# A change to a kernel

A Trainium2 kernel in raw Bass. Each change is traced through the code before it is run; then its result is given, and at the end why.

## The inputs

From the reference program:

~~~python
kernel_name = 'mk_dlrm_tower_d1_rec_r8_5f7763'
~~~

The reference program's inputs, by name, type and shape:

~~~text
r_dense: float32 [512, 128]
ids: int32 [512, 26]
tbl_0: float32 [125000, 128]
tbl_1: float32 [12500, 128]
tbl_2: float32 [1000, 128]
tbl_3: float32 [12500, 128]
tbl_4: float32 [1000, 128]
tbl_5: float32 [12500, 128]
tbl_6: float32 [12500, 128]
tbl_7: float32 [12500, 128]
tbl_8: float32 [1000, 128]
tbl_9: float32 [1000, 128]
tbl_10: float32 [12500, 128]
tbl_11: float32 [12500, 128]
tbl_12: float32 [12500, 128]
tbl_13: float32 [12500, 128]
tbl_14: float32 [1000, 128]
tbl_15: float32 [1000, 128]
tbl_16: float32 [1250, 128]
tbl_17: float32 [1250, 128]
tbl_18: float32 [1250, 128]
tbl_19: float32 [1000, 128]
tbl_20: float32 [1000, 128]
tbl_21: float32 [1250, 128]
tbl_22: float32 [1000, 128]
tbl_23: float32 [1000, 128]
tbl_24: float32 [1000, 128]
tbl_25: float32 [1000, 128]
W_top1: float32 [479, 512]
b_top1: float32 [512]
W_top2: float32 [512, 256]
b_top2: float32 [256]
W_top3: float32 [256, 1]
~~~

## The kernel

This version passes the check below.

~~~python
import concourse.bass as bass
from concourse import mybir
from contextlib import ExitStack
BATCH = 512
TABLES = 26
DIM = 128
VECTORS = TABLES + 1
HIDDEN1, HIDDEN2 = 512, 256
PAIRS = VECTORS * (VECTORS - 1) // 2
TILE = 128
TILES = BATCH // TILE
QUADS = 4
QUAD = 32
GROUPS = TILE // QUADS
HALF = GROUPS // 2
HALF_CYCLE = (VECTORS - 1) // 2
FOLDED = HALF_CYCLE + 1
SLABS = -(-FOLDED // QUADS)
K1 = SLABS + 1
CHUNKS1, CHUNKS2 = HIDDEN1 // 128, HIDDEN2 // 128
ROWS = [125000, 12500, 1000, 12500, 1000, 12500, 12500, 12500, 1000, 1000, 12500, 12500, 12500, 12500,
        1000, 1000, 1250, 1250, 1250, 1000, 1000, 1250, 1000, 1000, 1000, 1000]
LOOKUPS = 7
LOOKED_UP = [f for f in range(TABLES) if ROWS[f] == min(ROWS)][:LOOKUPS]
GATHERED = [f for f in range(TABLES) if f not in LOOKED_UP]
NG = len(GATHERED)
CHUNKS = 8
TABLE_PARTS = min(ROWS) // CHUNKS
ORDER = [0] + [f + 1 for f in LOOKED_UP + GATHERED]
KEPT = 1 + len(LOOKED_UP)
GROUP = 4
SETS = [list(range(a, min(a + GROUP, NG))) for a in range(0, NG, GROUP)]
ACT_SETS, DVE_SETS = (len(SETS) + 1) // 2, len(SETS) // 2
ID_CUT = GROUP * (len(SETS) // 2)
ID_PARTS = [(0, ID_CUT), (ID_CUT, NG)]
def slab_columns(s):
    return (FOLDED - s + QUADS - 1) // QUADS
def build(nc, dense, ids, lookup_ids, row_ids, tables, w1, w2, b2, w3, keep_low, y):
    fp32, fp32r, i32 = mybir.dt.float32, mybir.dt.float32r, mybir.dt.int32
    ALU = mybir.AluOpType
    ACT = mybir.ActivationFunctionType
    with ExitStack() as ctx:
        def sb(name, shape, dt=fp32):
            return ctx.enter_context(nc.sbuf_tensor(name, shape, dt))
        def ps(name, shape):
            return ctx.enter_context(nc.psum_tensor(name, shape, fp32))
        def sem(name):
            return ctx.enter_context(nc.semaphore(name))
        identity = sb("identity", [128, 128])
        id_part = [sb(f"id_part{h}", [TILE, b - a], i32) for h, (a, b) in enumerate(ID_PARTS)]
        dense_rows = sb("dense_rows", [TILE, TILES, DIM])
        row_ids_sb = sb("row_ids_sb", [TABLE_PARTS, CHUNKS])
        table_sb = [sb(f"table_sb{i}", [TABLE_PARTS, CHUNKS, DIM]) for i in range(LOOKUPS)]
        ids_sb = [sb(f"ids_sb{i}", [TABLE_PARTS, BATCH], i32) for i in range(LOOKUPS)]
        high = [sb(f"high{i}", [TABLE_PARTS, CHUNKS, DIM], fp32r) for i in range(2)]
        low = [sb(f"low{i}", [TABLE_PARTS, CHUNKS, DIM], fp32r) for i in range(2)]
        onehot = [sb(f"onehot{i}", [TABLE_PARTS, CHUNKS, BATCH], fp32r) for i in range(2)]
        rows = sb("rows", [TILE, NG, DIM])
        kept = sb("kept", [DIM, KEPT, BATCH])
        vectors = sb("vectors", [DIM, TILE, VECTORS])
        folded = sb("folded", [128, FOLDED, GROUPS])
        pairs = sb("pairs", [128, SLABS, TILE])
        keep_low_sb = sb("keep_low_sb", [128, FOLDED - 1], i32)
        w1_sb = sb("w1_sb", [128, K1, HIDDEN1])
        w2_sb = sb("w2_sb", [128, CHUNKS1, HIDDEN2])
        b2_sb = sb("b2_sb", [128, CHUNKS2])
        w3_sb = sb("w3_sb", [128, CHUNKS2])
        h1 = sb("h1", [128, CHUNKS1, TILE])
        h2 = sb("h2", [128, CHUNKS2, TILE])
        y_sb = sb("y_sb", [1, BATCH])
        turned = [ps(f"turned{i}", [DIM, GROUP, TILE]) for i in range(2)]
        gram = ps("gram", [128, 2, HALF, 32])
        kept_ps = [ps(f"kept_ps{i}", [DIM, BATCH]) for i in range(2)]
        h1_ps = ps("h1_ps", [128, CHUNKS1, TILE])
        h2_ps = ps("h2_ps", [128, 4, TILE])
        y_ps = h2_ps[0:1, CHUNKS2, :]
        s_ids = [sem(f"s_ids{h}") for h in range(2)]
        s_dense = sem("s_dense")
        s_mask = sem("s_mask")
        s_w1 = sem("s_w1")
        s_w2 = sem("s_w2")
        s_b2 = sem("s_b2")
        s_w3 = sem("s_w3")
        s_out = sem("s_out")
        s_gathered = [sem(f"s_gathered{k}") for k in range(len(SETS))]
        s_identity = sem("s_identity")
        s_pairs_init = sem("s_pairs_init")
        s_gram_zero = sem("s_gram_zero")
        s_row_ids = sem("s_row_ids")
        s_table = [sem(f"s_table{i}") for i in range(LOOKUPS)]
        s_lookup_ids = [sem(f"s_lookup_ids{i}") for i in range(LOOKUPS)]
        s_high = sem("s_high")
        s_low = sem("s_low")
        s_onehot = sem("s_onehot")
        s_kept_ps = sem("s_kept_ps")
        s_kept = sem("s_kept")
        s_turned = sem("s_turned")
        s_vec_act = sem("s_vec_act")
        s_vec_dve = sem("s_vec_dve")
        s_vec_kept = sem("s_vec_kept")
        s_gram = sem("s_gram")
        s_far = sem("s_far")
        s_folded = sem("s_folded")
        s_pairs_act = sem("s_pairs_act")
        s_pairs_dve = sem("s_pairs_dve")
        s_h1_ps = sem("s_h1_ps")
        s_h1 = sem("s_h1")
        s_h2_ps = sem("s_h2_ps")
        s_h2 = sem("s_h2")
        s_y_ps = sem("s_y_ps")
        s_y = sem("s_y")
        block = ctx.enter_context(nc.Block())
        @block.sync
        def _(sp):
            for h, (a, b) in enumerate(ID_PARTS):
                sp.dma_start(id_part[h][:], ids[0, :, a:b]).then_inc(s_ids[h], 16)
            sp.dma_start(row_ids_sb[:], row_ids).then_inc(s_row_ids, 16)
            for i, f in enumerate(LOOKED_UP):
                sp.dma_start(table_sb[i][:], tables[f].rearrange("(p c) d -> p c d", c=CHUNKS)).then_inc(s_table[i], 16)
                sp.dma_start(ids_sb[i][:], lookup_ids[i:i + 1, :].partition_broadcast(TABLE_PARTS)
                             .rearrange("p o b -> p (o b)")).then_inc(s_lookup_ids[i], 16)
            sp.dma_start(keep_low_sb[:], keep_low).then_inc(s_mask, 16)
            sp.dma_start(w1_sb[:], w1).then_inc(s_w1, 16)
            sp.dma_start(w2_sb[:], w2.rearrange("(k p) n -> p k n", p=128)).then_inc(s_w2, 16)
            sp.dma_start(b2_sb[:], b2).then_inc(s_b2, 16)
            sp.dma_start(w3_sb[:], w3).then_inc(s_w3, 16)
            with sp.Fori(1, TILES) as t:
                for h, (a, b) in enumerate(ID_PARTS):
                    sp.wait_ge(s_ids[h], 16)
                    for k, members in enumerate(SETS):
                        if a <= members[0] < b:
                            sp.wait_ge(s_gathered[k], t * (16 * len(members)))
                    sp.dma_start(id_part[h][:], ids[bass.ds(t, 1), :, a:b].rearrange("o p f -> (o p) f"))\
                      .then_inc(s_ids[h], 16)
            sp.wait_ge(s_y, TILES)
            sp.dma_start(y.rearrange("b o -> o b"), y_sb[:]).then_inc(s_out, 16)
            sp.wait_ge(s_out, 16)
        @block.gpsimd
        def _(pool):
            pool.memset(identity[:], 0.0).then_inc(s_identity, 1)
            pool.wait_ge(s_identity, 1)
            pool.affine_select(out=identity[:], in_=identity[:], compare_op=ALU.not_equal, fill=1.0, base=0,
                               pattern=[[-1, 128]], channel_multiplier=1).then_inc(s_identity, 1)
            pool.memset(pairs[:], 0.0).then_inc(s_pairs_init, 1)
            pool.wait_ge(s_pairs_init, 1)
            pool.affine_select(out=pairs[:, 0, :], in_=pairs[:, 0, :], compare_op=ALU.not_equal, fill=1.0,
                               base=-VECTORS, pattern=[[0, TILE]], channel_multiplier=1).then_inc(s_pairs_init, 1)
            def gather_tile(t, first):
                for h, (a, b) in enumerate(ID_PARTS):
                    pool.wait_ge(s_ids[h], t * 16 + 16)
                    for k, members in enumerate(SETS):
                        if not a <= members[0] < b:
                            continue
                        if not first:
                            turned_before = pool.snap(t * len(SETS) + (k + 1 - len(SETS)))
                            pool.wait_ge(s_pairs_init, 2)
                            pool.wait_ge(s_turned, turned_before)
                        for g in members:
                            pool.indirect_dma_start(rows[:, g, :], None, tables[GATHERED[g]],
                                                    bass.IndirectOffsetOnAxis(id_part[h][:, g - a:g - a + 1], 0))\
                                .then_inc(s_gathered[k], 16)
            gather_tile(0, first=True)
            with pool.Fori(1, TILES) as t:
                gather_tile(t, first=False)
        @block.tensor
        def _(pe):
            def turn_set(t, k, first):
                members = SETS[k]
                pe.wait_ge(s_gathered[k], t * (16 * len(members)) + 16 * len(members))
                evacuated, per_tile = (s_vec_dve, DVE_SETS) if k % 2 else (s_vec_act, ACT_SETS)
                if not first or k >= 2:
                    pe.wait_ge(evacuated, t * per_tile + k // 2)
                for i, g in enumerate(members):
                    last = pe.transpose(turned[k % 2][:, i, :], rows[:, g, :], identity[:])
                last.then_inc(s_turned, 1)
            def layer1(t):
                pe.wait_ge(s_pairs_act, t + 1)
                pe.wait_ge(s_pairs_dve, 2 * t + 2)
                for c in range(CHUNKS1):
                    for k in range(SLABS):
                        pe.matmul(h1_ps[:, c, :], w1_sb[:, k, c * 128:c * 128 + 128], pairs[:, k, :],
                                  start=(k == 0), stop=False)
                    last = pe.matmul(h1_ps[:, c, :], w1_sb[:, SLABS, c * 128:c * 128 + 128],
                                     kept[:, 0, bass.ds(t * TILE, TILE)], start=False, stop=True)
                last.then_inc(s_h1_ps, 1)
            def layer2(t):
                pe.wait_ge(s_h1, t + 1)
                for c in range(CHUNKS2):
                    for k in range(CHUNKS1):
                        last = pe.matmul(h2_ps[:, c, :], w2_sb[:, k, c * 128:c * 128 + 128], h1[:, k, :],
                                         start=(k == 0), stop=(k == CHUNKS1 - 1))
                last.then_inc(s_h2_ps, 1)
            def layer3(t):
                pe.wait_ge(s_h2, t + 1)
                for k in range(CHUNKS2):
                    last = pe.matmul(y_ps, w3_sb[:, k:k + 1], h2[:, k, :], start=(k == 0), stop=(k == CHUNKS2 - 1))
                last.then_inc(s_y_ps, 1)
            def gram_tile(t, first):
                pe.wait_ge(s_vec_act, t * ACT_SETS + ACT_SETS)
                pe.wait_ge(s_vec_dve, t * DVE_SETS + DVE_SETS)
                pe.wait_ge(s_vec_kept, t + 1)
                for g in range(GROUPS):
                    if not first and g % HALF == 0:
                        pe.wait_ge(s_folded, 2 * t + (g // HALF - 1))
                    for q in range(QUADS):
                        v = vectors[:, q * GROUPS + g, :]
                        last = pe.matmul(gram[q * QUAD:q * QUAD + VECTORS, g // HALF, g % HALF, 0:VECTORS], v, v,
                                         start=True, stop=True)
                    if g % HALF == HALF - 1:
                        last.then_inc(s_gram, 1)
            pe.wait_ge(s_identity, 2)
            pe.wait_ge(s_dense, 16)
            for j in range(TILES):
                last = pe.transpose(kept_ps[0][:, j * TILE:j * TILE + TILE], dense_rows[:, j, :], identity[:])
            last.then_inc(s_kept_ps, 1)
            def look_up(i):
                pe.wait_ge(s_high, i + 1)
                pe.wait_ge(s_low, i + 1)
                if i >= 1:
                    pe.wait_ge(s_kept, i)
                out = kept_ps[(i + 1) % 2]
                for c in range(CHUNKS):
                    pe.wait_ge(s_onehot, CHUNKS * i + c + 1)
                    pe.matmul(out[:], high[i % 2][:, c, :], onehot[i % 2][:, c, :], start=(c == 0), stop=False)
                    last = pe.matmul(out[:], low[i % 2][:, c, :], onehot[i % 2][:, c, :],
                                     start=False, stop=(c == CHUNKS - 1))
                last.then_inc(s_kept_ps, 1)
            look_up(0)
            for i in range(1, LOOKUPS):
                look_up(i)
                if i - 1 < len(SETS):
                    turn_set(0, i - 1, first=True)
            for k in range(LOOKUPS - 1, len(SETS)):
                turn_set(0, k, first=True)
            pe.wait_ge(s_gram_zero, 1)
            gram_tile(0, first=True)
            pe.wait_ge(s_w1, 16)
            pe.wait_ge(s_w2, 16)
            pe.wait_ge(s_w3, 16)
            with pe.Fori(1, TILES) as t:
                turn_set(t, 0, first=False)
                turn_set(t, 1, first=False)
                layer1(t - 1)
                turn_set(t, 2, first=False)
                layer2(t - 1)
                turn_set(t, 3, first=False)
                layer3(t - 1)
                for k in range(4, len(SETS)):
                    turn_set(t, k, first=False)
                gram_tile(t, first=False)
            layer1(TILES - 1)
            layer2(TILES - 1)
            layer3(TILES - 1)
        def set_columns(k):
            a = KEPT + SETS[k][0]
            return vectors[:, :, a:a + len(SETS[k])].rearrange("p b v -> p v b")
        def move(copy, s, q, h):
            n, a = slab_columns(s), h * HALF
            return copy(pairs[s * QUAD:s * QUAD + VECTORS, 0:n, q * GROUPS + a:q * GROUPS + a + HALF],
                        folded[q * QUAD:q * QUAD + VECTORS, s:FOLDED:QUADS, a:a + HALF])
        ACT_MOVES = [(s, q) for s in range(QUADS) for q in (0, 1)]
        DVE_MOVES = [(s, q) for s in range(QUADS) for q in (2, 3)]
        @block.scalar
        def _(act):
            act.dma_start(dense_rows[:], dense.rearrange("(j p) d -> p j d", p=TILE)).then_inc(s_dense, 16)
            def take_set(t, k):
                act.wait_ge(s_turned, t * len(SETS) + k + 1)
                act.copy(set_columns(k), turned[0][:, 0:len(SETS[k]), :]).then_inc(s_vec_act, 1)
            def take_kept(t, first):
                if not first:
                    act.wait_ge(s_gram, 2 * t)
                act.copy(vectors[:, :, 0:KEPT].rearrange("p b v -> p v b"),
                         kept[:, :, bass.ds(t * TILE, TILE)]).then_inc(s_vec_kept, 1)
            def move_pairs(t, first):
                if not first:
                    act.wait_ge(s_h1_ps, t)
                for h in range(2):
                    act.wait_ge(s_folded, 2 * t + (h + 1))
                    for s, q in ACT_MOVES:
                        last = move(act.copy, s, q, h)
                last.then_inc(s_pairs_act, 1)
            def relu1(t):
                act.wait_ge(s_h1_ps, t + 1)
                act.activation(h1[:], h1_ps[:], ACT.Relu).then_inc(s_h1, 1)
            def relu2(t):
                act.wait_ge(s_h2_ps, t + 1)
                for c in range(CHUNKS2):
                    last = act.activation(h2[:, c, :], h2_ps[:, c, :], ACT.Relu, bias=b2_sb[:, c:c + 1])
                last.then_inc(s_h2, 1)
            def split_high(i):
                act.wait_ge(s_table[i], 16)
                if i >= 2:
                    act.wait_ge(s_kept_ps, i)
                act.copy(high[i % 2][:], table_sb[i][:]).then_inc(s_high, 1)
            def keep(v):
                act.wait_ge(s_kept_ps, v + 1)
                act.copy(kept[:, v, :], kept_ps[v % 2][:]).then_inc(s_kept, 1)
            split_high(0)
            split_high(1)
            keep(0)
            keep(1)
            for i in range(2, LOOKUPS):
                split_high(i)
                keep(i)
                if i % 2 == 0 and i - 2 < len(SETS):
                    take_set(0, i - 2)
            keep(LOOKUPS)
            for k in range((LOOKUPS - 1) // 2 * 2, len(SETS), 2):
                take_set(0, k)
            act.wait_ge(s_kept, KEPT)
            take_kept(0, first=True)
            act.wait_ge(s_pairs_init, 2)
            move_pairs(0, first=True)
            act.wait_ge(s_b2, 16)
            with act.Fori(1, TILES) as t:
                take_kept(t, first=False)
                take_set(t, 0)
                relu1(t - 1)
                take_set(t, 2)
                relu2(t - 1)
                for k in range(4, len(SETS), 2):
                    take_set(t, k)
                move_pairs(t, first=False)
            relu1(TILES - 1)
            relu2(TILES - 1)
        @block.vector
        def _(dve):
            dve.memset(gram[:], 0.0).then_inc(s_gram_zero, 1)
            def take_set(t, k):
                dve.wait_ge(s_turned, t * len(SETS) + k + 1)
                dve.tensor_copy(set_columns(k), turned[1][:, 0:len(SETS[k]), :]).then_inc(s_vec_dve, 1)
            def fold(t, h, first):
                dve.wait_ge(s_gram, 2 * t + (h + 1))
                if not first:
                    dve.wait_ge(s_pairs_act, t)
                half = folded[:, :, h * HALF:h * HALF + HALF]
                columns = gram[:, h].rearrange("p g c -> p c g")
                dve.tensor_copy(half, columns[:, HALF_CYCLE:VECTORS]).then_inc(s_far, 1)
                dve.wait_ge(s_mask, 16)
                dve.wait_ge(s_far, 2 * t + (h + 1))
                dve.copy_predicated(half[:, 0:HALF_CYCLE],
                                    keep_low_sb[:].unsqueeze(2).to_broadcast([128, HALF_CYCLE, HALF]),
                                    columns[:, 0:HALF_CYCLE]).then_inc(s_folded, 1)
            def move_pairs(t, h, first):
                dve.wait_ge(s_folded, 2 * t + (h + 1))
                if not first:
                    dve.wait_ge(s_h1_ps, t)
                for s, q in DVE_MOVES:
                    last = move(dve.tensor_copy, s, q, h)
                last.then_inc(s_pairs_dve, 1)
            def take_y(t):
                dve.wait_ge(s_y_ps, t + 1)
                dve.tensor_copy(y_sb[:, bass.ds(t * TILE, TILE)], y_ps).then_inc(s_y, 1)
            def split_low(i):
                dve.wait_ge(s_high, i + 1)
                if i >= 2:
                    dve.wait_ge(s_kept_ps, i)
                dve.tensor_tensor(low[i % 2][:], table_sb[i][:], high[i % 2][:].bitcast(fp32), ALU.subtract)\
                   .then_inc(s_low, 1)
            def one_hot(i):
                dve.wait_ge(s_lookup_ids[i], 16)
                for c in range(CHUNKS):
                    dve.tensor_scalar(onehot[i % 2][:, c, :], ids_sb[i][:], row_ids_sb[:, c:c + 1], None,
                                      ALU.is_equal).then_inc(s_onehot, 1)
            dve.wait_ge(s_row_ids, 16)
            for i in range(LOOKUPS):
                split_low(i)
                one_hot(i)
                if i % 2 == 0 and 0 < i <= len(SETS):
                    take_set(0, i - 1)
            for k in range((LOOKUPS - 1) // 2 * 2 + 1, len(SETS), 2):
                take_set(0, k)
            dve.wait_ge(s_pairs_init, 2)
            for h in range(2):
                fold(0, h, first=True)
                move_pairs(0, h, first=True)
            with dve.Fori(1, TILES) as t:
                take_set(t, 1)
                take_set(t, 3)
                take_y(t - 1)
                for k in range(5, len(SETS), 2):
                    take_set(t, k)
                for h in range(2):
                    fold(t, h, first=False)
                    move_pairs(t, h, first=False)
            take_y(TILES - 1)
def kernel(**inputs):
    import numpy as np
    import concourse.bacc as bacc
    from concourse.bass_utils import run_bass_kernel_spmd
    w_top1 = np.asarray(inputs["W_top1"])
    w1 = np.zeros((128, K1, HIDDEN1), w_top1.dtype)
    keep_low = np.zeros((128, HALF_CYCLE), np.int32)
    for c in range(FOLDED):
        s, k = c % QUADS, c // QUADS
        for n in range(VECTORS):
            for m in (c, c + HALF_CYCLE):
                if c == HALF_CYCLE and m == c:
                    continue
                if 1 <= (m - n) % VECTORS <= HALF_CYCLE:
                    a, b = sorted((ORDER[n], ORDER[m]))
                    w1[s * QUAD + n, k] = w_top1[a * VECTORS - a * (a + 1) // 2 + b - a - 1]
                    if m == c:
                        for q in range(QUADS):
                            keep_low[q * QUAD + n, c] = 1
    w1[VECTORS, 0] = np.asarray(inputs["b_top1"])
    w1[:, SLABS] = w_top1[PAIRS:]
    arrays = {
        "dense": np.asarray(inputs["r_dense"]),
        "ids": np.ascontiguousarray(np.asarray(inputs["ids"])[:, GATHERED].reshape(TILES, TILE, NG)),
        "lookup_ids": np.ascontiguousarray(np.asarray(inputs["ids"])[:, LOOKED_UP].T),
        "row_ids": np.arange(TABLE_PARTS * CHUNKS, dtype=np.float32).reshape(TABLE_PARTS, CHUNKS),
        "w1": w1,
        "w2": np.asarray(inputs["W_top2"]),
        "b2": np.ascontiguousarray(np.asarray(inputs["b_top2"]).reshape(CHUNKS2, 128).T),
        "w3": np.ascontiguousarray(np.asarray(inputs["W_top3"]).reshape(CHUNKS2, 128).T),
        "keep_low": keep_low,
    }
    for f in range(TABLES):
        arrays[f"table{f}"] = np.asarray(inputs[f"tbl_{f}"])
    nc = bacc.Bacc("TRN2", target_bir_lowering=False, num_devices=1)
    ins = {n: nc.dram_tensor(n, a.shape, mybir.dt.from_np(a.dtype), kind="ExternalInput").ap()
           for n, a in arrays.items()}
    y = nc.dram_tensor("y", (BATCH, 1), mybir.dt.float32, kind="ExternalOutput").ap()
    build(nc, ins["dense"], ins["ids"], ins["lookup_ids"], ins["row_ids"], [ins[f"table{f}"] for f in range(TABLES)],
          ins["w1"], ins["w2"], ins["b2"], ins["w3"], ins["keep_low"], y)
    return run_bass_kernel_spmd(nc, [arrays], core_ids=[0]).results[0]["y"]
~~~

## The check

Each version is built for the chip and then run in the instruction-level simulator with its race detector on. The run must end, and the outputs must be finite and agree with the reference within bounds. A version can fail by a data race, a semaphore race, a deadlock, NaN or inf, wrong values, a read of memory that it has not written, or a refusal by the build. The simulator fills memory that was never written with NaN and refuses most reads of bytes that still belong to an earlier tile.

## Change 1, to the kernel above

~~~diff
--- before.py
+++ after.py
@@ -20,22 +20,33 @@
 CHUNKS1, CHUNKS2 = HIDDEN1 // 128, HIDDEN2 // 128
 ROWS = [125000, 12500, 1000, 12500, 1000, 12500, 12500, 12500, 1000, 1000, 12500, 12500, 12500, 12500,
         1000, 1000, 1250, 1250, 1250, 1000, 1000, 1250, 1000, 1000, 1000, 1000]
-LOOKUPS = 7
+EARLY, LATE = 3, 5
+LOOKUPS = EARLY + LATE
 LOOKED_UP = [f for f in range(TABLES) if ROWS[f] == min(ROWS)][:LOOKUPS]
 GATHERED = [f for f in range(TABLES) if f not in LOOKED_UP]
 NG = len(GATHERED)
+LOAD_AHEAD = 3
 CHUNKS = 8
 TABLE_PARTS = min(ROWS) // CHUNKS
 ORDER = [0] + [f + 1 for f in LOOKED_UP + GATHERED]
-KEPT = 1 + len(LOOKED_UP)
+KEPT = 1 + LOOKUPS
 GROUP = 4
 SETS = [list(range(a, min(a + GROUP, NG))) for a in range(0, NG, GROUP)]
+LATE_SETS = [list(range(a, min(a + GROUP, LATE))) for a in range(0, LATE, GROUP)]
 ACT_SETS, DVE_SETS = (len(SETS) + 1) // 2, len(SETS) // 2
 ID_CUT = GROUP * (len(SETS) // 2)
 ID_PARTS = [(0, ID_CUT), (ID_CUT, NG)]
+OPENING = [("look", 0), ("look", 1), ("turn", 0), ("look", 2), ("turn", 1), ("look", 3), ("turn", 2), ("turn", 3),
+           ("look", 4), ("turn", 4), ("turn", 5), ("turn", 6), ("gram", 0)] + \
+          [("look", i) for i in range(5, LOOKUPS)]
+assert sorted(i for step, i in OPENING if step == "look") == list(range(LOOKUPS))
+assert sorted(i for step, i in OPENING if step == "turn") == list(range(len(SETS) + len(LATE_SETS)))
+def first_sample(i):
+    return 0 if i < EARLY else TILE
+assert len(SETS) == 5, "the steps of a tile are laid out for five sets"
 def slab_columns(s):
     return (FOLDED - s + QUADS - 1) // QUADS
-def build(nc, dense, ids, lookup_ids, row_ids, tables, w1, w2, b2, w3, keep_low, y):
+def build(nc, dense, ids, lookup_ids, late_ids, row_ids, tables, w1, w2, b2, w3, keep_low, y):
     fp32, fp32r, i32 = mybir.dt.float32, mybir.dt.float32r, mybir.dt.int32
     ALU = mybir.AluOpType
     ACT = mybir.ActivationFunctionType
@@ -55,6 +66,8 @@
         high = [sb(f"high{i}", [TABLE_PARTS, CHUNKS, DIM], fp32r) for i in range(2)]
         low = [sb(f"low{i}", [TABLE_PARTS, CHUNKS, DIM], fp32r) for i in range(2)]
         onehot = [sb(f"onehot{i}", [TABLE_PARTS, CHUNKS, BATCH], fp32r) for i in range(2)]
+        late_id_sb = sb("late_id_sb", [TILE, LATE], i32)
+        late_rows = sb("late_rows", [TILE, LATE, DIM])
         rows = sb("rows", [TILE, NG, DIM])
         kept = sb("kept", [DIM, KEPT, BATCH])
         vectors = sb("vectors", [DIM, TILE, VECTORS])
@@ -71,8 +84,10 @@
         turned = [ps(f"turned{i}", [DIM, GROUP, TILE]) for i in range(2)]
         gram = ps("gram", [128, 2, HALF, 32])
         kept_ps = [ps(f"kept_ps{i}", [DIM, BATCH]) for i in range(2)]
-        h1_ps = ps("h1_ps", [128, CHUNKS1, TILE])
+        h1_ps = ps("h1_ps", [128, 4, TILE])
         h2_ps = ps("h2_ps", [128, 4, TILE])
+        layer1_ps = [h1_ps[:, c, :] for c in range(CHUNKS1 - 1)] + [kept_ps[0][:, 0:TILE]]
+        layer2_ps = [h2_ps[:, c, :] for c in range(CHUNKS2 - 1)] + [kept_ps[1][:, 0:TILE]]
         y_ps = h2_ps[0:1, CHUNKS2, :]
         s_ids = [sem(f"s_ids{h}") for h in range(2)]
         s_dense = sem("s_dense")
@@ -87,6 +102,11 @@
         s_pairs_init = sem("s_pairs_init")
         s_gram_zero = sem("s_gram_zero")
         s_row_ids = sem("s_row_ids")
+        s_late_ids = sem("s_late_ids")
+        s_late_gathered = [sem(f"s_late_gathered{j}") for j in range(len(LATE_SETS))]
+        s_late_turned = sem("s_late_turned")
+        s_late_act = sem("s_late_act")
+        s_late_dve = sem("s_late_dve")
         s_table = [sem(f"s_table{i}") for i in range(LOOKUPS)]
         s_lookup_ids = [sem(f"s_lookup_ids{i}") for i in range(LOOKUPS)]
         s_high = sem("s_high")
@@ -115,15 +135,26 @@
             for h, (a, b) in enumerate(ID_PARTS):
                 sp.dma_start(id_part[h][:], ids[0, :, a:b]).then_inc(s_ids[h], 16)
             sp.dma_start(row_ids_sb[:], row_ids).then_inc(s_row_ids, 16)
-            for i, f in enumerate(LOOKED_UP):
-                sp.dma_start(table_sb[i][:], tables[f].rearrange("(p c) d -> p c d", c=CHUNKS)).then_inc(s_table[i], 16)
-                sp.dma_start(ids_sb[i][:], lookup_ids[i:i + 1, :].partition_broadcast(TABLE_PARTS)
+            sp.dma_start(late_id_sb[:], late_ids).then_inc(s_late_ids, 16)
+            def load_table(i):
+                a = first_sample(i)
+                sp.dma_start(table_sb[i][:], tables[LOOKED_UP[i]].rearrange("(p c) d -> p c d", c=CHUNKS))\
+                  .then_inc(s_table[i], 16)
+                sp.dma_start(ids_sb[i][:, a:], lookup_ids[i:i + 1, a:].partition_broadcast(TABLE_PARTS)
                              .rearrange("p o b -> p (o b)")).then_inc(s_lookup_ids[i], 16)
+            for i in range(LOAD_AHEAD):
+                load_table(i)
+            for i in range(LOAD_AHEAD, EARLY + 3):
+                sp.wait_ge(s_low, i - LOAD_AHEAD + 1)
+                load_table(i)
             sp.dma_start(keep_low_sb[:], keep_low).then_inc(s_mask, 16)
             sp.dma_start(w1_sb[:], w1).then_inc(s_w1, 16)
             sp.dma_start(w2_sb[:], w2.rearrange("(k p) n -> p k n", p=128)).then_inc(s_w2, 16)
             sp.dma_start(b2_sb[:], b2).then_inc(s_b2, 16)
             sp.dma_start(w3_sb[:], w3).then_inc(s_w3, 16)
+            for i in range(EARLY + 3, LOOKUPS):
+                sp.wait_ge(s_low, i - LOAD_AHEAD + 1)
+                load_table(i)
             with sp.Fori(1, TILES) as t:
                 for h, (a, b) in enumerate(ID_PARTS):
                     sp.wait_ge(s_ids[h], 16)
@@ -160,6 +191,12 @@
                                                     bass.IndirectOffsetOnAxis(id_part[h][:, g - a:g - a + 1], 0))\
                                 .then_inc(s_gathered[k], 16)
             gather_tile(0, first=True)
+            pool.wait_ge(s_late_ids, 16)
+            for j, members in enumerate(LATE_SETS):
+                for g in members:
+                    pool.indirect_dma_start(late_rows[:, g, :], None, tables[LOOKED_UP[EARLY + g]],
+                                            bass.IndirectOffsetOnAxis(late_id_sb[:, g:g + 1], 0))\
+                        .then_inc(s_late_gathered[j], 16)
             with pool.Fori(1, TILES) as t:
                 gather_tile(t, first=False)
         @block.tensor
@@ -173,32 +210,60 @@
                 for i, g in enumerate(members):
                     last = pe.transpose(turned[k % 2][:, i, :], rows[:, g, :], identity[:])
                 last.then_inc(s_turned, 1)
+            def turn_late(j):
+                pe.wait_ge(s_late_gathered[j], 16 * len(LATE_SETS[j]))
+                n = len(SETS) + j
+                pe.wait_ge(s_vec_dve if n % 2 else s_vec_act, DVE_SETS if n % 2 else ACT_SETS)
+                if j >= 2:
+                    pe.wait_ge(s_late_dve if n % 2 else s_late_act, j // 2)
+                for i, g in enumerate(LATE_SETS[j]):
+                    last = pe.transpose(turned[n % 2][:, i, :], late_rows[:, g, :], identity[:])
+                last.then_inc(s_late_turned, 1)
+            def pairs_ready(t, h):
+                pe.wait_ge(s_pairs_act, 2 * t + (h + 1))
+                pe.wait_ge(s_pairs_dve, 2 * t + (h + 1))
+            def layer1_chunk(c, out, of_pairs, of_dense):
+                for k in range(SLABS):
+                    pe.matmul(out, w1_sb[:, k, c * 128:c * 128 + 128], of_pairs(pairs[:, k, :]),
+                              start=(k == 0), stop=False)
+                return pe.matmul(out, w1_sb[:, SLABS, c * 128:c * 128 + 128], of_dense, start=False, stop=True)
             def layer1(t):
-                pe.wait_ge(s_pairs_act, t + 1)
-                pe.wait_ge(s_pairs_dve, 2 * t + 2)
+                pairs_ready(t, 1)
                 for c in range(CHUNKS1):
-                    for k in range(SLABS):
-                        pe.matmul(h1_ps[:, c, :], w1_sb[:, k, c * 128:c * 128 + 128], pairs[:, k, :],
-                                  start=(k == 0), stop=False)
-                    last = pe.matmul(h1_ps[:, c, :], w1_sb[:, SLABS, c * 128:c * 128 + 128],
-                                     kept[:, 0, bass.ds(t * TILE, TILE)], start=False, stop=True)
-                last.then_inc(s_h1_ps, 1)
+                    last = layer1_chunk(c, layer1_ps[c], lambda x: x, kept[:, 0, bass.ds(t * TILE, TILE)])
+                    if c >= CHUNKS1 - 2:
+                        last.then_inc(s_h1_ps, 1)
+            def layer1_by_halves(t):
+                def half(x, h):
+                    return x.rearrange("p (q g) -> p q g", q=QUADS)[:, :, h * HALF:h * HALF + HALF]
+                for h in range(2):
+                    pairs_ready(t, h)
+                    for c in range(CHUNKS1):
+                        last = layer1_chunk(c, half(layer1_ps[c], h), lambda x: half(x, h),
+                                            half(kept[:, 0, t * TILE:t * TILE + TILE], h))
+                        if h == 1 and c >= CHUNKS1 - 2:
+                            last.then_inc(s_h1_ps, 1)
             def layer2(t):
-                pe.wait_ge(s_h1, t + 1)
+                pe.wait_ge(s_h1, 2 * t + 1)
                 for c in range(CHUNKS2):
                     for k in range(CHUNKS1):
-                        last = pe.matmul(h2_ps[:, c, :], w2_sb[:, k, c * 128:c * 128 + 128], h1[:, k, :],
+                        if c == 0 and k == CHUNKS1 - 1:
+                            pe.wait_ge(s_h1, 2 * t + 2)
+                        last = pe.matmul(layer2_ps[c], w2_sb[:, k, c * 128:c * 128 + 128], h1[:, k, :],
                                          start=(k == 0), stop=(k == CHUNKS1 - 1))
-                last.then_inc(s_h2_ps, 1)
+                    last.then_inc(s_h2_ps, 1)
             def layer3(t):
-                pe.wait_ge(s_h2, t + 1)
                 for k in range(CHUNKS2):
+                    pe.wait_ge(s_h2, CHUNKS2 * t + (k + 1))
                     last = pe.matmul(y_ps, w3_sb[:, k:k + 1], h2[:, k, :], start=(k == 0), stop=(k == CHUNKS2 - 1))
                 last.then_inc(s_y_ps, 1)
             def gram_tile(t, first):
                 pe.wait_ge(s_vec_act, t * ACT_SETS + ACT_SETS)
                 pe.wait_ge(s_vec_dve, t * DVE_SETS + DVE_SETS)
                 pe.wait_ge(s_vec_kept, t + 1)
+                if first:
+                    pe.wait_ge(s_late_act, sum((len(SETS) + j) % 2 == 0 for j in range(len(LATE_SETS))))
+                    pe.wait_ge(s_late_dve, sum((len(SETS) + j) % 2 == 1 for j in range(len(LATE_SETS))))
                 for g in range(GROUPS):
                     if not first and g % HALF == 0:
                         pe.wait_ge(s_folded, 2 * t + (g // HALF - 1))
@@ -218,22 +283,25 @@
                 pe.wait_ge(s_low, i + 1)
                 if i >= 1:
                     pe.wait_ge(s_kept, i)
-                out = kept_ps[(i + 1) % 2]
+                a = first_sample(i)
+                out = kept_ps[(i + 1) % 2][:, a:]
                 for c in range(CHUNKS):
                     pe.wait_ge(s_onehot, CHUNKS * i + c + 1)
-                    pe.matmul(out[:], high[i % 2][:, c, :], onehot[i % 2][:, c, :], start=(c == 0), stop=False)
-                    last = pe.matmul(out[:], low[i % 2][:, c, :], onehot[i % 2][:, c, :],
+                    pe.matmul(out, high[i % 2][:, c, :], onehot[i % 2][:, c, a:], start=(c == 0), stop=False)
+                    last = pe.matmul(out, low[i % 2][:, c, :], onehot[i % 2][:, c, a:],
                                      start=False, stop=(c == CHUNKS - 1))
                 last.then_inc(s_kept_ps, 1)
-            look_up(0)
-            for i in range(1, LOOKUPS):
-                look_up(i)
-                if i - 1 < len(SETS):
-                    turn_set(0, i - 1, first=True)
-            for k in range(LOOKUPS - 1, len(SETS)):
-                turn_set(0, k, first=True)
-            pe.wait_ge(s_gram_zero, 1)
-            gram_tile(0, first=True)
+            for step, i in OPENING:
+                if step == "look":
+                    look_up(i)
+                elif step == "turn" and i < len(SETS):
+                    turn_set(0, i, first=True)
+                elif step == "turn":
+                    turn_late(i - len(SETS))
+                else:
+                    pe.wait_ge(s_gram_zero, 1)
+                    gram_tile(0, first=True)
+            pe.wait_ge(s_kept, KEPT)
             pe.wait_ge(s_w1, 16)
             pe.wait_ge(s_w2, 16)
             pe.wait_ge(s_w3, 16)
@@ -245,15 +313,17 @@
                 layer2(t - 1)
                 turn_set(t, 3, first=False)
                 layer3(t - 1)
-                for k in range(4, len(SETS)):
-                    turn_set(t, k, first=False)
+                turn_set(t, 4, first=False)
                 gram_tile(t, first=False)
-            layer1(TILES - 1)
+            layer1_by_halves(TILES - 1)
             layer2(TILES - 1)
             layer3(TILES - 1)
         def set_columns(k):
             a = KEPT + SETS[k][0]
             return vectors[:, :, a:a + len(SETS[k])].rearrange("p b v -> p v b")
+        def late_columns(j):
+            a = 1 + EARLY + LATE_SETS[j][0]
+            return vectors[:, :, a:a + len(LATE_SETS[j])].rearrange("p b v -> p v b")
         def move(copy, s, q, h):
             n, a = slab_columns(s), h * HALF
             return copy(pairs[s * QUAD:s * QUAD + VECTORS, 0:n, q * GROUPS + a:q * GROUPS + a + HALF],
@@ -269,24 +339,27 @@
             def take_kept(t, first):
                 if not first:
                     act.wait_ge(s_gram, 2 * t)
-                act.copy(vectors[:, :, 0:KEPT].rearrange("p b v -> p v b"),
-                         kept[:, :, bass.ds(t * TILE, TILE)]).then_inc(s_vec_kept, 1)
+                n = 1 + EARLY if first else KEPT
+                act.copy(vectors[:, :, 0:n].rearrange("p b v -> p v b"),
+                         kept[:, 0:n, bass.ds(t * TILE, TILE)]).then_inc(s_vec_kept, 1)
             def move_pairs(t, first):
                 if not first:
-                    act.wait_ge(s_h1_ps, t)
+                    act.wait_ge(s_h1_ps, 2 * t)
                 for h in range(2):
                     act.wait_ge(s_folded, 2 * t + (h + 1))
                     for s, q in ACT_MOVES:
                         last = move(act.copy, s, q, h)
-                last.then_inc(s_pairs_act, 1)
+                    last.then_inc(s_pairs_act, 1)
             def relu1(t):
-                act.wait_ge(s_h1_ps, t + 1)
-                act.activation(h1[:], h1_ps[:], ACT.Relu).then_inc(s_h1, 1)
+                last = CHUNKS1 - 1
+                act.wait_ge(s_h1_ps, 2 * t + 1)
+                act.activation(h1[:, 0:last, :], h1_ps[:, 0:last, :], ACT.Relu).then_inc(s_h1, 1)
+                act.wait_ge(s_h1_ps, 2 * t + 2)
+                act.activation(h1[:, last, :], layer1_ps[last], ACT.Relu).then_inc(s_h1, 1)
             def relu2(t):
-                act.wait_ge(s_h2_ps, t + 1)
                 for c in range(CHUNKS2):
-                    last = act.activation(h2[:, c, :], h2_ps[:, c, :], ACT.Relu, bias=b2_sb[:, c:c + 1])
-                last.then_inc(s_h2, 1)
+                    act.wait_ge(s_h2_ps, CHUNKS2 * t + (c + 1))
+                    act.activation(h2[:, c, :], layer2_ps[c], ACT.Relu, bias=b2_sb[:, c:c + 1]).then_inc(s_h2, 1)
             def split_high(i):
                 act.wait_ge(s_table[i], 16)
                 if i >= 2:
@@ -294,23 +367,30 @@
                 act.copy(high[i % 2][:], table_sb[i][:]).then_inc(s_high, 1)
             def keep(v):
                 act.wait_ge(s_kept_ps, v + 1)
-                act.copy(kept[:, v, :], kept_ps[v % 2][:]).then_inc(s_kept, 1)
+                a = first_sample(v - 1)
+                act.copy(kept[:, v, a:], kept_ps[v % 2][:, a:]).then_inc(s_kept, 1)
             split_high(0)
             split_high(1)
             keep(0)
-            keep(1)
-            for i in range(2, LOOKUPS):
-                split_high(i)
-                keep(i)
-                if i % 2 == 0 and i - 2 < len(SETS):
-                    take_set(0, i - 2)
-            keep(LOOKUPS)
-            for k in range((LOOKUPS - 1) // 2 * 2, len(SETS), 2):
-                take_set(0, k)
+            for step, i in OPENING:
+                if step == "look":
+                    keep(i + 1)
+                    if i + 2 < LOOKUPS:
+                        split_high(i + 2)
+                    if i == EARLY - 1:
+                        act.wait_ge(s_kept, 1 + EARLY)
+                        take_kept(0, first=True)
+                elif step == "turn" and i % 2 == 0:
+                    if i < len(SETS):
+                        take_set(0, i)
+                    else:
+                        j = i - len(SETS)
+                        act.wait_ge(s_late_turned, j + 1)
+                        act.copy(late_columns(j), turned[0][:, 0:len(LATE_SETS[j]), :]).then_inc(s_late_act, 1)
+                elif step == "gram":
+                    act.wait_ge(s_pairs_init, 2)
+                    move_pairs(0, first=True)
             act.wait_ge(s_kept, KEPT)
-            take_kept(0, first=True)
-            act.wait_ge(s_pairs_init, 2)
-            move_pairs(0, first=True)
             act.wait_ge(s_b2, 16)
             with act.Fori(1, TILES) as t:
                 take_kept(t, first=False)
@@ -318,8 +398,7 @@
                 relu1(t - 1)
                 take_set(t, 2)
                 relu2(t - 1)
-                for k in range(4, len(SETS), 2):
-                    take_set(t, k)
+                take_set(t, 4)
                 move_pairs(t, first=False)
             relu1(TILES - 1)
             relu2(TILES - 1)
@@ -332,7 +411,7 @@
             def fold(t, h, first):
                 dve.wait_ge(s_gram, 2 * t + (h + 1))
                 if not first:
-                    dve.wait_ge(s_pairs_act, t)
+                    dve.wait_ge(s_pairs_act, 2 * t)
                 half = folded[:, :, h * HALF:h * HALF + HALF]
                 columns = gram[:, h].rearrange("p g c -> p c g")
                 dve.tensor_copy(half, columns[:, HALF_CYCLE:VECTORS]).then_inc(s_far, 1)
@@ -344,7 +423,7 @@
             def move_pairs(t, h, first):
                 dve.wait_ge(s_folded, 2 * t + (h + 1))
                 if not first:
-                    dve.wait_ge(s_h1_ps, t)
+                    dve.wait_ge(s_h1_ps, 2 * t)
                 for s, q in DVE_MOVES:
                     last = move(dve.tensor_copy, s, q, h)
                 last.then_inc(s_pairs_dve, 1)
@@ -359,27 +438,32 @@
                    .then_inc(s_low, 1)
             def one_hot(i):
                 dve.wait_ge(s_lookup_ids[i], 16)
+                a = first_sample(i)
                 for c in range(CHUNKS):
-                    dve.tensor_scalar(onehot[i % 2][:, c, :], ids_sb[i][:], row_ids_sb[:, c:c + 1], None,
+                    dve.tensor_scalar(onehot[i % 2][:, c, a:], ids_sb[i][:, a:], row_ids_sb[:, c:c + 1], None,
                                       ALU.is_equal).then_inc(s_onehot, 1)
             dve.wait_ge(s_row_ids, 16)
-            for i in range(LOOKUPS):
-                split_low(i)
-                one_hot(i)
-                if i % 2 == 0 and 0 < i <= len(SETS):
-                    take_set(0, i - 1)
-            for k in range((LOOKUPS - 1) // 2 * 2 + 1, len(SETS), 2):
-                take_set(0, k)
-            dve.wait_ge(s_pairs_init, 2)
-            for h in range(2):
-                fold(0, h, first=True)
-                move_pairs(0, h, first=True)
+            for step, i in OPENING:
+                if step == "look":
+                    split_low(i)
+                    one_hot(i)
+                elif step == "turn" and i % 2 == 1:
+                    if i < len(SETS):
+                        take_set(0, i)
+                    else:
+                        j = i - len(SETS)
+                        dve.wait_ge(s_late_turned, j + 1)
+                        dve.tensor_copy(late_columns(j), turned[1][:, 0:len(LATE_SETS[j]), :])\
+                           .then_inc(s_late_dve, 1)
+                elif step == "gram":
+                    dve.wait_ge(s_pairs_init, 2)
+                    for h in range(2):
+                        fold(0, h, first=True)
+                        move_pairs(0, h, first=True)
             with dve.Fori(1, TILES) as t:
                 take_set(t, 1)
                 take_set(t, 3)
                 take_y(t - 1)
-                for k in range(5, len(SETS), 2):
-                    take_set(t, k)
                 for h in range(2):
                     fold(t, h, first=False)
                     move_pairs(t, h, first=False)
@@ -409,6 +493,7 @@
         "dense": np.asarray(inputs["r_dense"]),
         "ids": np.ascontiguousarray(np.asarray(inputs["ids"])[:, GATHERED].reshape(TILES, TILE, NG)),
         "lookup_ids": np.ascontiguousarray(np.asarray(inputs["ids"])[:, LOOKED_UP].T),
+        "late_ids": np.ascontiguousarray(np.asarray(inputs["ids"])[:TILE, LOOKED_UP[EARLY:]]),
         "row_ids": np.arange(TABLE_PARTS * CHUNKS, dtype=np.float32).reshape(TABLE_PARTS, CHUNKS),
         "w1": w1,
         "w2": np.asarray(inputs["W_top2"]),
@@ -422,6 +507,6 @@
     ins = {n: nc.dram_tensor(n, a.shape, mybir.dt.from_np(a.dtype), kind="ExternalInput").ap()
            for n, a in arrays.items()}
     y = nc.dram_tensor("y", (BATCH, 1), mybir.dt.float32, kind="ExternalOutput").ap()
-    build(nc, ins["dense"], ins["ids"], ins["lookup_ids"], ins["row_ids"], [ins[f"table{f}"] for f in range(TABLES)],
+    build(nc, ins["dense"], ins["ids"], ins["lookup_ids"], ins["late_ids"], ins["row_ids"], [ins[f"table{f}"] for f in range(TABLES)],
           ins["w1"], ins["w2"], ins["b2"], ins["w3"], ins["keep_low"], y)
     return run_bass_kernel_spmd(nc, [arrays], core_ids=[0]).results[0]["y"]
~~~

### Trace

1. The diff, hunk by hunk.
 - Constants: LOOKUPS 7 to 8 (EARLY 3, LATE 5), LATE_SETS, the OPENING list, first_sample.
 - Buffers: late_id_sb and late_rows. The fourth layer-1 chunk goes to `kept_ps[0][:, 0:TILE]`, the second layer-2 chunk to `kept_ps[1][:, 0:TILE]`.
 - Semaphores: six late ones. s_h1_ps, s_h1, s_h2_ps, s_h2 and s_pairs_act now rise by 2 per tile.
 - SP: table loads throttled by s_low; id loads cut to samples from `a`.
 - Pool: five late gathers for tile 0.
 - PE: turn_late, layer1_by_halves, lookups cut to `a:`, the OPENING order, a wait on s_kept.
 - ACT and DVE: the same OPENING order, late copies, finer increments.
 - Host: late_ids.

2. Constants. The 1000-row tables are 2, 4, 8, 9, 14, 15, 19, 20, 22 to 25; the first eight end at 20. NG = 18, so SETS has lengths 4,4,4,4,2: five sets, ACT_SETS 3, DVE_SETS 2, ID_CUT 8. LATE_SETS is [0..3],[4]. Turns 0..6 and looks 0..7 match both asserts. KEPT = 9, and 9 + 18 = 27 = VECTORS.

3. Space. Tables take 32768 bytes, ids 16384, onehot 32768, high and low 16384, kept 18432, vectors 13824, rows 9216, late_rows 2560, w1 10240; with the rest the total is near 168 KB, far below the limit. PSUM: turned 2 banks, gram 2, kept_ps 2, h1_ps 1, h2_ps 1, which is 8. Semaphores are about 60.

4. Who writes vectors for tile 0? take_kept(first) copies kept columns 0:4 after `act.wait_ge(s_kept, 1 + EARLY)`, which keep(3) satisfies. late_columns(0) is 4:8, late_columns(1) is 8:9, and sets fill 9:27. Column 4+g holds `tables[LOOKED_UP[EARLY + g]]`, the same table that lookup 3+g serves later. late_ids is `[:TILE, LOOKED_UP[EARLY:]]`, shape [128,5], in the same order.

5. Is kept[:, 4:9, 0:128], never written, ever read? take_kept(t) for t = 1, 2, 3 reads columns 128 and up, and keep(v) for v = 4..8 writes `a:` with a = 128. Layer 1 reads only kept[:, 0], filled whole because first_sample(-1) = 0. ids_sb[i][:, :128] and onehot[.., :128] for i >= 3 are likewise read only from `a:`. No unwritten read.

6. The late gathers. Four DMAs add 64 to s_late_gathered[0], and the wait is for 64; one adds 16 to the other. Only complete totals are waited for, as the Trainium skill's DMA page asks when DMAs share a semaphore. The offsets come from late_id_sb after s_late_ids 16, and nothing rewrites it.

7. turned reuse. turn_late(0): n = 5, turned[1], waits s_vec_dve 2 (sets 1 and 3 evacuated). turn_late(1): n = 6, turned[0], waits s_vec_act 3. Can turn_set(1, 0), which waits only for s_vec_act 3, overwrite turned[0] before late set 1 is copied? gram_tile(0) on PE first waits s_late_act 1 and s_late_dve 1, and it precedes turn_set(1, 0). Closed.

8. Opening cycle check. ACT: high0, high1, keep0; look0: keep1, high2; look1: keep2, high3; set0; look2: keep3, high4, take_kept; look3: keep4, high5; set2; look4: keep5, high6; set4; late1; gram moves; keep6, high7; keep7; keep8. DVE: look0, 1, 2, set1, look3, set3, look4, late0, gram, look5, 6, 7. PE look i needs high i+1, low i+1 and kept i. Look 4 needs low 5, from DVE after set3, which needs s_turned 4, issued earlier on PE. Look 5 needs low 6, after the DVE fold and moves, which need s_gram already issued and s_mask. Look 7 needs high7, after keep6, which needs look 5. No cycle.

9. SP in that picture. Tables 3, 4, 5 wait s_low 1, 2, 3; the mask and weights follow. high6 waits table 6, which needs s_low 4: split_low(3) needs high3, already on ACT before keep3. Table 7 needs s_low 5 from look4 on DVE, whose high4 comes at look2; it is consumed by high7 after the gram step. The id prefetch for tile 1 comes after that and feeds only tile-1 gathers. No cycle.

10. Double buffers. split_high(i) and split_low(i) wait s_kept_ps i, one for dense plus lookups 0..i-2, so half i%2 is free; one_hot follows split_low in order. kept_ps[(i+1)%2] was last emptied by keep(i-1), giving s_kept i, which look_up waits for. Cutting the lookup to 384 columns keeps each group in one bank, and start clears the bits for that bank only.

11. New PSUM homes. Layer1(0) writes kept_ps[0], last read by keep(8). PE waits `s_kept, KEPT` = 9 and keeps 0..8 give 9. Loop trip t = 1: s_h1_ps reaches 1 after chunk 2 and 2 after chunk 3. ACT reads the h1_ps bank at 1 while PE writes the kept_ps[0] bank, so the banks differ. Trip t = 2 waits for 3 and 4, and the final call for 7 and 8. Layer1(t) overwrites only after layer2(t-1) waited s_h1 2t.

12. Layer 2 and 3. Chunk 0 is in the h2_ps bank, chunk 1 in kept_ps[1]. relu2 reads h2_ps[:, 0] at s_h2_ps 2t+1 while PE fills kept_ps[1]. Layer 3 writes y_ps in the h2_ps bank only after s_h2 2t+1, when that read is over; it may run beside ACT reading kept_ps[1]. Its second matmul waits 2t+2, which also frees kept_ps[1]. Can layer2(t) hit the h2_ps bank during take_y(t-1)? DVE issues take_y(t-1) before move_pairs(t), and layer1(t) waits s_pairs_dve 2t+2. Closed. The PSUM page's collision rule, per bank and quadrant, is met.

13. h1 and h2 overwrite. relu1(t) waits on layer 1 matmuls issued after layer2(t-1); relu2(t) waits on layer 2 matmuls issued after layer3(t-1). The TensorE page states that matmuls complete in program order, so both hold.

14. Pair counts. s_pairs_act is 2t+h+1; fold waits 2t, both halves of the tile before. The moves wait s_h1_ps 2t, both increments of layer1(t-1). Consistent.

15. layer1_by_halves(3). Moves for half h write columns q*32 + 16h .. +16 for q = 0..3; half(x, h) selects exactly these, and shapes [128,4,16] agree in pairs, kept and output. It waits 7 for h = 0 and 8 for h = 1. While h = 0 is read, ACT and DVE write the other 16 columns of each q: disjoint bytes. Does start=True in h = 1 spoil h = 0? It clears bits, not data, and each five-matmul group ends before the next start. ACT reads only after s_h1_ps 7 and 8, from h = 1. The bank is not touched by ACT before that. Closed.

16. The id load: `lookup_ids[i:i + 1, a:]` has o stride 512, count 1, and b count 384 for i >= 3. Merging "(o b)" is contiguous only because o has count 1. The addresses are right; whether rearrange accepts it is builder behaviour not printed, so it remains a small risk.

17. Weighing. No fault was found. The riskiest new access is the layer-1 fourth chunk in kept_ps[0], closed by `pe.wait_ge(s_kept, KEPT)` and by layer 2's wait on s_h1 2t+2. The half-tile reads of pairs are next, closed by pairs_ready. The forecast is a pass, with the size-one merge as the residue.

Verdict before the run: it passes the check (chance of passing: 88 in 100).

### Result

The version passed the check.

## Why change 1 passed

A near version failed with a data race:

~~~text
PsumBankConflict: PSUM bank conflict (core 0): Activation READ(h1_ps) and the earlier PE WRITE(h1_ps) both use PSUM bank 6, partitions 0-31, and nothing orders them: the earlier instruction is PE instruction #343 and engine Activation is only synchronized with PE instructions through #338.
Prior Instruction I-780 :  PE Matmult out=[dt.float32@h1_ps_set+384:[[512, 128], [1, 128]]] in=[dt.float32@kept_set:R[PE_tmp_763][[5632, 128], [1, 128]], dt.float32@w1_sb_set+2432:[[2560, 128], [1, 128]]] start_tensor_calc=False stop_tensor_calc=True tile_size=(128, 128) tile_position=(0, 0)  update:S[s_h1_ps]++1
[cut]
~~~

From that version to this one (the hunks that bear on the fault; 4 others are left out):

~~~diff
--- before.py
+++ after.py
@@ -85,6 +85,8 @@
         gram = ps("gram", [128, 2, HALF, 32])
         kept_ps = [ps(f"kept_ps{i}", [DIM, BATCH]) for i in range(2)]
-        h1_ps = ps("h1_ps", [128, CHUNKS1, TILE])
+        h1_ps = ps("h1_ps", [128, 4, TILE])
         h2_ps = ps("h2_ps", [128, 4, TILE])
+        layer1_ps = [h1_ps[:, c, :] for c in range(CHUNKS1 - 1)] + [kept_ps[0][:, 0:TILE]]
+        layer2_ps = [h2_ps[:, c, :] for c in range(CHUNKS2 - 1)] + [kept_ps[1][:, 0:TILE]]
         y_ps = h2_ps[0:1, CHUNKS2, :]
         s_ids = [sem(f"s_ids{h}") for h in range(2)]
@@ -229,5 +231,5 @@
                 pairs_ready(t, 1)
                 for c in range(CHUNKS1):
-                    last = layer1_chunk(c, h1_ps[:, c, :], lambda x: x, kept[:, 0, bass.ds(t * TILE, TILE)])
+                    last = layer1_chunk(c, layer1_ps[c], lambda x: x, kept[:, 0, bass.ds(t * TILE, TILE)])
                     if c >= CHUNKS1 - 2:
                         last.then_inc(s_h1_ps, 1)
@@ -238,5 +240,5 @@
                     pairs_ready(t, h)
                     for c in range(CHUNKS1):
-                        last = layer1_chunk(c, half(h1_ps[:, c, :], h), lambda x: half(x, h),
+                        last = layer1_chunk(c, half(layer1_ps[c], h), lambda x: half(x, h),
                                             half(kept[:, 0, t * TILE:t * TILE + TILE], h))
                         if h == 1 and c >= CHUNKS1 - 2:
@@ -248,5 +250,5 @@
                         if c == 0 and k == CHUNKS1 - 1:
                             pe.wait_ge(s_h1, 2 * t + 2)
-                        last = pe.matmul(h2_ps[:, c, :], w2_sb[:, k, c * 128:c * 128 + 128], h1[:, k, :],
+                        last = pe.matmul(layer2_ps[c], w2_sb[:, k, c * 128:c * 128 + 128], h1[:, k, :],
                                          start=(k == 0), stop=(k == CHUNKS1 - 1))
                     last.then_inc(s_h2_ps, 1)
@@ -300,4 +302,5 @@
                     pe.wait_ge(s_gram_zero, 1)
                     gram_tile(0, first=True)
+            pe.wait_ge(s_kept, KEPT)
             pe.wait_ge(s_w1, 16)
             pe.wait_ge(s_w2, 16)
@@ -348,11 +352,13 @@
                     last.then_inc(s_pairs_act, 1)
             def relu1(t):
-                for i, (a, b) in enumerate([(0, CHUNKS1 - 1), (CHUNKS1 - 1, CHUNKS1)]):
-                    act.wait_ge(s_h1_ps, 2 * t + (i + 1))
-                    act.activation(h1[:, a:b, :], h1_ps[:, a:b, :], ACT.Relu).then_inc(s_h1, 1)
+                last = CHUNKS1 - 1
+                act.wait_ge(s_h1_ps, 2 * t + 1)
+                act.activation(h1[:, 0:last, :], h1_ps[:, 0:last, :], ACT.Relu).then_inc(s_h1, 1)
+                act.wait_ge(s_h1_ps, 2 * t + 2)
+                act.activation(h1[:, last, :], layer1_ps[last], ACT.Relu).then_inc(s_h1, 1)
             def relu2(t):
                 for c in range(CHUNKS2):
                     act.wait_ge(s_h2_ps, CHUNKS2 * t + (c + 1))
-                    act.activation(h2[:, c, :], h2_ps[:, c, :], ACT.Relu, bias=b2_sb[:, c:c + 1]).then_inc(s_h2, 1)
+                    act.activation(h2[:, c, :], layer2_ps[c], ACT.Relu, bias=b2_sb[:, c:c + 1]).then_inc(s_h2, 1)
             def split_high(i):
                 act.wait_ge(s_table[i], 16)
~~~

The place most exposed is layer 1. ACT starts on chunks 0 to 2 at `act.wait_ge(s_h1_ps, 2 * t + 1)`, while PE may still be writing chunk 3. That is safe because `layer1_ps` puts chunk 3 in `kept_ps[0][:, 0:TILE]`, a different bank from the `h1_ps` that ACT reads.

The near version had the same early wait, but chunk 3 lay in `h1_ps[:, c, :]`. Its message names PE I-780, writing at `h1_ps_set+384` (chunk 3) and raising `s_h1_ps`. Activation was synchronized only through PE #338, five instructions before #343: exactly chunk 3's five matmuls. The columns are disjoint; the bank is not. The rule, in the message and on the skill page on PSUM, is that two engines need an order per bank and 32-partition quadrant.

Layer 2 is split in the same way: chunk 1 goes to `kept_ps[1]` while ACT reads chunk 0 in `h2_ps`. The near version kept both in `h2_ps`; that conflict is likely, not run. The borrowed banks are free because `pe.wait_ge(s_kept, KEPT)` waits for all nine `keep` copies. The kernel before the change raised `s_h1_ps` and `s_h2_ps` once, after the last matmul, so no read overlapped a write.

The trace in hindsight. The forecast was right. Step 11 decided it: "ACT reads the h1_ps bank at 1 while PE writes the kept_ps[0] bank", with 9 keeps against `KEPT` = 9. Step 12 did the same for layer 2 and `y_ps`. Recounted: 18 gathered tables, 60 semaphores, about 168 KB per partition, 8 PSUM banks, final waits 7 and 8. Step 16 left open a point of the builder, whether `rearrange("p o b -> p (o b)")` accepts the sliced id row; the pass settles that it builds and gives right values in the simulator. How the chip behaves was not run.

To carry over. When one completion wait on a PSUM tile is split so that a reader starts before the last matmuls end, check that the chunks still being written lie in another bank or 32-partition quadrant, not just other columns, and that any borrowed bank has been fully read first.
